# A change to a kernel

A Trainium2 kernel in raw Bass. Each change is traced through the code before it is run; then its result is given, and at the end why.

## The inputs

From the reference program:

~~~python
kernel_name = 'mk_gnn_resnorm_d2_gnn_r16_6e7d3a'
~~~

The reference program's inputs, by name, type and shape:

~~~text
x: float32 [6250, 256]
src: int32 [100000]
dst: int32 [100000]
edge_attr_64: float32 [100000, 64]
L0_gnn_theta_w: float32 [256, 256]
L0_gnn_theta_b: float32 [256]
L0_gnn_phi_w: float32 [256, 256]
L0_gnn_phi_b: float32 [256]
L1_gnn_W_in: float32 [256, 256]
L1_gnn_b_in: float32 [256]
L1_gnn_W_u0: float32 [320, 256]
L1_gnn_b_u0: float32 [256]
L1_gnn_W_u1: float32 [320, 256]
L1_gnn_b_u1: float32 [256]
L1_gnn_W_ro: float32 [256, 256]
L1_gnn_b_ro: float32 [256]
~~~

## The kernel

This version passes the check below.

~~~python
import concourse.bass as bass
from concourse import mybir
from concourse.alu_op_type import AluOpType as ALU
from contextlib import ExitStack
P = 128
NODES, EDGES, D, ED = 6250, 100000, 256, 64
KH = D // P
BODY = 16
TURNS = -(-EDGES // (P * BODY))
STEPS = TURNS * BODY
SLOTS = P * STEPS
CH = 4
NCH = BODY // CH
PAIRS = BODY // 2
BANKS = 4
HALF = BODY // 2
TILES = -(-NODES // P)
GT = 7
GROUPS = TILES // GT
NPAD = TILES * P
ROUNDS = 3
EPS = 1e-5
LOWEST = -3.0e38
FAR = 1 << 20
NONE_LOW, NONE_ZERO, SPARE = SLOTS, SLOTS + 1, SLOTS + 2
QSTEPS = 12
NORM_STEPS = 3 * GT + 2
CONV, IN, NEXT0, NEXT1, OUT = range(5)
assert GROUPS * GT == TILES and TURNS == TILES
def gnn_kernel(nc, a):
    f32, bf16, i32 = mybir.dt.float32, mybir.dt.bfloat16, mybir.dt.int32
    ACT = mybir.ActivationFunctionType
    tables = [nc.dram_tensor(f"table{r}", [NPAD, D], f32, kind="Internal").ap() for r in range(ROUNDS)]
    runs = nc.dram_tensor("runs", [SPARE + P, D], f32, kind="Internal").ap()
    runs_by_part = runs[0:SLOTS, :].rearrange("(p t) f -> p t f", p=P)
    x1T = nc.dram_tensor("x1T", [P, TILES * D], f32, kind="Internal").ap()
    halves = lambda w: w.rearrange("(h k) o -> k h o", h=KH)
    ctx = ExitStack()
    with ctx:
        def sb(name, shape, dt=f32):
            return ctx.enter_context(nc.sbuf_tensor(name, shape, dt))
        def sem(name):
            return ctx.enter_context(nc.semaphore(name))
        x_sb = sb("x_sb", [P, TILES, D])
        hv_sb = sb("hv_sb", [P, TILES, D])
        gath = sb("gath", [P, BODY, D])
        hist = sb("hist", [P, BODY, D])
        he_sb = sb("he_sb", [P, NCH, CH // 2 * P])
        src_sb = sb("src_sb", [P, STEPS], i32)
        dst_i = sb("dst_i", [P, STEPS], i32)
        dst_f = sb("dst_f", [P, STEPS + 1])
        keep = sb("keep", [P, STEPS])
        lift = sb("lift", [P, STEPS])
        idx_ring = sb("idx_ring", [P, BODY], i32)
        end_low = sb("end_low", [P, TILES], i32)
        end_zero = sb("end_zero", [P, TILES], i32)
        fix_from = sb("fix_from", [P, 1], i32)
        fix_to = sb("fix_to", [P, 1], i32)
        fix_rows = sb("fix_rows", [P, D])
        fix_T = sb("fix_T", [P, KH, P])
        lastrow = sb("lastrow", [P, P])
        lastrow_i = sb("lastrow_i", [P, P], i32)
        joins = sb("joins", [P, P])
        joins_lift = sb("joins_lift", [P, P])
        w_theta = sb("w_theta", [P, KH, D])
        w_phi = sb("w_phi", [P, KH, D])
        w_diff = sb("w_diff", [P, KH, D])
        w_in = sb("w_in", [P, KH, D])
        w_inT = sb("w_inT", [P, KH, D])
        w_n0 = sb("w_n0", [P, KH, D])
        w_in_n0 = sb("w_in_n0", [P, KH, D])
        w_n1 = sb("w_n1", [P, KH, D])
        w_ro = sb("w_ro", [P, KH, D])
        w_e = [sb(f"w_e{r}", [P, 2 * D]) for r in range(2)]
        b_in_col = sb("b_in_col", [P, KH])
        b_in_cols = sb("b_in_cols", [P, KH, P])
        b_full = sb("b_full", [P, 5, D])
        b_add = sb("b_add", [P, D])
        b_parts = sb("b_parts", [P, 5, D], bf16)
        rest = sb("rest", [P, 5, D])
        part = [sb(f"part{n}", [P, 5, D], bf16) for n in range(3)]
        row_is = sb("row_is", [P, 3])
        ones_bf = sb("ones_bf", [P, P], bf16)
        none_rows = sb("none_rows", [1, 2 * D])
        ident = sb("ident", [P, P])
        col_no = sb("col_no", [P, P])
        part_no = sb("part_no", [P, 1])
        node_no = sb("node_no", [P, 1])
        bounds = sb("bounds", [P, 2])
        next_i = sb("next_i", [P, 2], i32)
        next_f = sb("next_f", [P, 2])
        onehot = sb("onehot", [P, P])
        above = sb("above", [P, P])
        junk = sb("junk", [P, STEPS])
        counts = sb("counts", [P, 3])
        found = sb("found", [P, 4])
        at_end = sb("at_end", [P, 4])
        back_T = sb("back_T", [P, D])
        stats = sb("stats", [P, GT, nc.vector.BN_STATS_DIM])
        mv = sb("mv", [P, GT, nc.vector.BN_AGGR_DIM])
        std = sb("std", [P, GT])
        rstd = sb("rstd", [P, GT])
        shift = sb("shift", [P, GT])
        eps_col = sb("eps_col", [P, 1])
        work = [gath[:, k, :] for k in range(GT)]
        xT_ring = [gath[:, GT + k, :] for k in range(GT)]
        turned = [hist[:, k, :] for k in range(GT)]
        staged = [hist[:, GT + k, :] for k in range(GT)]
        assert 2 * GT < BODY
        edge_ps = ctx.enter_context(nc.psum_tensor("edge_ps", [P, BANKS, 2 * D], f32))
        side_ps = ctx.enter_context(nc.psum_tensor("side_ps", [P, 4, 2 * D], f32))
        product_ps = [edge_ps[:, k // 2, (k % 2) * D:(k % 2 + 1) * D] for k in range(GT)]
        turned_ps = [side_ps[:, k // 2, (k % 2) * D:(k % 2 + 1) * D] for k in range(GT)]
        tile_pairs = [(k, min(k + 2, GT)) for k in range(0, GT, 2)]
        pair_end = [min(k - k % 2 + 2, GT) for k in range(GT)]
        query_ps = side_ps[:, 0:2, :].rearrange("p b f -> p (b f)")
        back_ps = side_ps[:, 2, 0:D]
        cleared = sem("cleared")
        conv_loaded = sem("conv_loaded")
        w_loaded = sem("w_loaded")
        x_loaded = sem("x_loaded")
        none_written = sem("none_written")
        consts_made = sem("consts_made")
        setup_step = sem("setup_step")
        weights_mult = sem("weights_mult")
        xT_landed = [sem(f"xT_landed{k}") for k in range(GT)]
        staged_written = sem("staged_written")
        waits_met = sem("waits_met")
        idx_ready = sem("idx_ready")
        gathered = [sem(f"gathered{c}") for c in range(NCH)]
        he_loaded = [sem(f"he_loaded{c}") for c in range(NCH)]
        pair_summed = sem("pair_summed")
        state_done = sem("state_done")
        stored = [sem(f"stored{h}") for h in range(2)]
        query = sem("query")
        dst_rows = sem("dst_rows")
        back_loaded = sem("back_loaded")
        back_product = sem("back_product")
        back_kept = sem("back_kept")
        fix_turned = sem("fix_turned")
        fix_scanned = sem("fix_scanned")
        fix_back = sem("fix_back")
        fix_read = sem("fix_read")
        fix_joined = sem("fix_joined")
        fix_written = sem("fix_written")
        row_landed = [sem(f"row_landed{k}") for k in range(GT)]
        tile_made = sem("tile_made")
        norm_step = sem("norm_step")
        std_ready = sem("std_ready")
        normed = sem("normed")
        x1_kept = sem("x1_kept")
        x1T_written = sem("x1T_written")
        tile_turned = sem("tile_turned")
        turned_out = sem("turned_out")
        product = sem("product")
        product_out = sem("product_out")
        conv_loads = [(w_theta[:, :, :], halves(a["theta_wT"])), (w_phi[:, :, :], halves(a["phi_wT"]))]
        weight_loads = [
            (src_sb[:, :], a["src"]), (dst_i[:, :], a["dst"]),
            (next_i[0:P - 1, 0:1], a["dst"][1:P, 0:1]), (next_i[0:P - 1, 1:2], a["dst"][1:P, STEPS - 1:STEPS]),
            (lastrow_i[:, :], a["dst_last"].partition_broadcast(P)),
            (w_inT[:, :, :], halves(a["W_inT"])), (w_n0[:, :, :], halves(a["W_u0"][0:D, :])),
            (b_in_col[:, :], a["b_in"].rearrange("(h k) -> k h", h=KH)),
            (rest[:, CONV, :], a["theta_b"].partition_broadcast(P)), (b_add[:, :], a["phi_b"].partition_broadcast(P)),
            (rest[:, NEXT0, :], a["b_u0"].partition_broadcast(P)),
            (b_full[:, IN, :], a["b_in"].partition_broadcast(P)),
            (b_full[:, NEXT1, :], a["b_u1"].partition_broadcast(P)),
            (b_full[:, OUT, :], a["b_ro"].partition_broadcast(P)),
            (w_in[:, :, :], halves(a["W_in"])), (w_n1[:, :, :], halves(a["W_u1"][0:D, :])),
            (w_ro[:, :, :], halves(a["W_ro"])),
        ] + [(w_e[r][ED * s:ED * (s + 1), D * s:D * (s + 1)], a[f"W_u{r}"][D:D + ED, :])
             for r in range(2) for s in range(2)]
        CLEARS = 3
        setup_at = {}
        def of_tile(t, g, k):
            return t[:, bass.ds(g * GT + k, 1), :].rearrange("p a f -> p (a f)")
        def of_group(t, g):
            return t[:, bass.ds(g * GT, GT), :]
        def wait_turnable(eng, r, g, k):
            if r == 0:
                eng.wait_ge(normed, g * GT + k + 1)
            else:
                eng.wait_ge(tile_made, (r - 1) * TILES + g * GT + k + 1)
        block = ctx.enter_context(nc.Block())
        @block.vector
        def _(dve):
            done = [0]
            V = nc.vector
            def after():
                dve.wait_ge(setup_step, done[0])
            def step(ins):
                ins.then_inc(setup_step, 1)
                done[0] += 1
            dve.sem_inc(state_done, 2 * BANKS)
            dve.sem_inc(query, 1)
            dve.sem_inc(back_kept, 1)
            V.memset(next_i[:, :], FAR).then_inc(cleared, 1)
            V.memset(w_e[0][:, :], 0.0).then_inc(cleared, 1)
            V.memset(w_e[1][:, :], 0.0).then_inc(cleared, 1)
            step(V.memset(none_rows[:, 0:D], LOWEST))
            step(V.memset(none_rows[:, D:], 0.0))
            setup_at["none rows"] = done[0]
            dve.wait_ge(conv_loaded, 16 * len(conv_loads))
            step(V.tensor_tensor(w_diff[:, :, :], w_phi[:, :, :], w_theta[:, :, :], ALU.subtract))
            setup_at["conv weights"] = done[0]
            step(V.memset(hist[:, BODY - 1, :], 0.0))
            step(V.memset(ones_bf[:, :], 1.0))
            step(V.memset(eps_col[:, :], EPS))
            dve.wait_ge(consts_made, 2)
            step(V.tensor_scalar(ident[:, :], col_no[:, :], part_no[:, 0:1], None, ALU.is_equal))
            for n in range(3):
                step(V.tensor_scalar(row_is[:, n:n + 1], part_no[:, :], float(n), None, ALU.is_equal))
            dve.wait_ge(w_loaded, 16 * len(weight_loads))
            for h in range(KH):
                step(V.tensor_copy(b_in_cols[:, h, :], b_in_col[:, h:h + 1].to_broadcast([P, P])))
            setup_at["b_in columns"] = done[0]
            step(V.tensor_copy(dst_f[:, 0:STEPS], dst_i[:, :]))
            step(V.tensor_scalar(dst_f[:, STEPS:], part_no[:, :], float(STEPS), None, ALU.mult))
            step(V.tensor_copy(next_f[:, :], next_i[:, :]))
            step(V.tensor_copy(lastrow[:, :], lastrow_i[:, :]))
            step(V.memset(keep[:, 0:1], 0.0))
            step(V.memset(joins[:, 0:1], 0.0))
            after()
            step(V.tensor_tensor(keep[:, 1:], dst_f[:, 1:STEPS], dst_f[:, 0:STEPS - 1], ALU.is_equal))
            step(V.tensor_tensor(joins[:, 1:], lastrow[:, 1:], lastrow[:, 0:P - 1], ALU.is_equal))
            step(V.tensor_copy(bounds[:, 0:1], dst_f[:, 0:1]))
            step(V.tensor_copy(bounds[:, 1:2], next_f[:, 0:1]))
            after()
            step(V.memset(bounds[0:1, 0:1], 0.0))
            step(V.tensor_scalar(lift[:, :], keep[:, :], 1.0, -LOWEST, ALU.subtract, ALU.mult))
            step(V.tensor_scalar(joins_lift[:, :], joins[:, :], 1.0, -LOWEST, ALU.subtract, ALU.mult))
            step(V.tensor_copy(node_no[:, :], part_no[:, :]))
            after()
            def pick_rows(q, along):
                dve.wait_ge(query, QSTEPS * q + 1)
                V.tensor_scalar(above[:, :], along, bounds[:, 0:1], None, ALU.is_ge).then_inc(query, 1)
                dve.wait_ge(query, QSTEPS * q + 2)
                V.scalar_tensor_tensor(onehot[:, :], along, bounds[:, 1:2], above[:, :], ALU.is_lt,
                                       ALU.mult).then_inc(query, 1)
            def find_ends(q, nodes, at_low, at_zero, by):
                dve.wait_ge(dst_rows, q + 1)
                n = [QSTEPS * q + 3]
                def then(ins):
                    ins.then_inc(query, 1)
                    n[0] += 1
                def earlier():
                    dve.wait_ge(query, n[0])
                then(V.tensor_scalar(junk[:, :], query_ps[:, 0:STEPS], nodes, 0.0, ALU.is_le, ALU.add,
                                     accum_out=counts[:, 0:1]))
                earlier()
                then(V.tensor_scalar(junk[:, :], query_ps[:, 0:STEPS], nodes, 0.0, ALU.is_lt, ALU.add,
                                     accum_out=counts[:, 1:2]))
                then(V.tensor_scalar(counts[:, 2:3], counts[:, 0:1], query_ps[:, STEPS:STEPS + 1], -1.0, ALU.add, ALU.add))
                earlier()
                then(V.tensor_tensor(found[:, 0:1], counts[:, 0:1], counts[:, 1:2], ALU.is_gt))
                for m, (none, at) in enumerate(((NONE_LOW, at_low), (NONE_ZERO, at_zero))):
                    then(V.tensor_scalar(found[:, 1 + m:2 + m], counts[:, 2:3], float(none), None, ALU.subtract))
                earlier()
                for m, (none, at) in enumerate(((NONE_LOW, at_low), (NONE_ZERO, at_zero))):
                    then(V.tensor_scalar(at, found[:, 1 + m:2 + m], found[:, 0:1], float(none), ALU.mult, ALU.add))
                then(V.tensor_scalar(bounds[:, :], bounds[:, :], by, None, ALU.subtract))
                then(V.tensor_scalar(node_no[:, :], node_no[:, :], by, None, ALU.add))
            pick_rows(0, lastrow[:, :])
            find_ends(0, dst_f[:, STEPS - 1:STEPS], at_end[:, 0:1], at_end[:, 1:2], 0.0)
            dve.wait_ge(query, QSTEPS + 1)
            step(V.tensor_copy(fix_from[:, :], at_end[:, 0:1]))
            step(V.tensor_tensor(at_end[:, 2:3], dst_f[:, STEPS - 1:STEPS], next_f[:, 1:2], ALU.not_equal))
            step(V.tensor_scalar(at_end[:, 3:4], part_no[:, :], float(SPARE), None, ALU.add))
            after()
            step(V.tensor_tensor(at_end[:, 0:1], at_end[:, 0:1], at_end[:, 3:4], ALU.subtract))
            after()
            step(V.scalar_tensor_tensor(fix_to[:, :], at_end[:, 0:1], at_end[:, 2:3], at_end[:, 3:4], ALU.mult, ALU.add))
            setup_at["rows to fix"] = done[0]
            dve.wait_ge(weights_mult, 1)
            step(V.tensor_copy(w_in_n0[:, :, :], side_ps[:, 2:4, 0:D]))
            step(V.tensor_tensor(b_full[:, NEXT0, :], side_ps[:, 2, D:], rest[:, NEXT0, :], ALU.add))
            step(V.tensor_tensor(b_full[:, CONV, :], rest[:, CONV, :], b_add[:, :], ALU.add))
            after()
            step(V.tensor_copy(part[0][:, :, :], b_full[:, :, :]))
            after()
            step(V.tensor_tensor(rest[:, :, :], b_full[:, :, :], part[0][:, :, :], ALU.subtract))
            after()
            step(V.tensor_copy(part[1][:, :, :], rest[:, :, :]))
            after()
            step(V.tensor_tensor(rest[:, :, :], rest[:, :, :], part[1][:, :, :], ALU.subtract))
            after()
            step(V.tensor_copy(part[2][:, :, :], rest[:, :, :]))
            step(V.tensor_scalar(b_parts[:, :, :], part[0][:, :, :], row_is[:, 0:1], None, ALU.mult))
            for m in (1, 2):
                after()
                step(V.scalar_tensor_tensor(b_parts[:, :, :], part[m][:, :, :], row_is[:, m:m + 1], b_parts[:, :, :],
                                            ALU.mult, ALU.add))
            setup_at["all"] = done[0]
            def edge_maxima(r, i):
                for j in range(BODY):
                    if r == 0 and j == HALF:
                        pick_rows(i + 1, col_no[:, :])
                    if j % HALF == 0:
                        dve.wait_ge(stored[j // HALF], (r * TURNS + i + 1) * 16)
                    if j % 2 == 0:
                        dve.wait_ge(pair_summed, (r * TURNS + i) * PAIRS + j // 2 + 1 + PAIRS)
                    dve.wait_ge(state_done, (r * TURNS + i) * BODY + j + 2 * BANKS)
                    fresh = lift if r == 0 else keep
                    V.scalar_tensor_tensor(hist[:, j, :], hist[:, (j - 1) % BODY, :], fresh[:, bass.ds(i * BODY + j, 1)],
                                           edge_ps[:, (j // 2) % BANKS, (j % 2) * D:(j % 2 + 1) * D],
                                           ALU.add if r == 0 else ALU.mult, ALU.max).then_inc(state_done, 1)
                if r == 0:
                    find_ends(i + 1, node_no[:, 0:1], end_low[:, bass.ds(i, 1)], end_zero[:, bass.ds(i, 1)], float(P))
                if r < 2:
                    dve.wait_ge(back_product, r * TILES + i + 2)
                    V.tensor_copy(hv_sb[:, bass.ds(i, 1), :].rearrange("p a f -> p (a f)"), back_ps).then_inc(back_kept, 1)
            def join_runs(r):
                dve.wait_ge(fix_turned, r + 1)
                for h in range(KH):
                    V.tensor_tensor_scan(fix_T[:, h, :], (joins_lift if r == 0 else joins)[:, :],
                                         side_ps[:, 0, h * P:(h + 1) * P], 0.0,
                                         ALU.add if r == 0 else ALU.mult, ALU.max).then_inc(fix_scanned, 1)
                dve.wait_ge(fix_back, r + 1)
                dve.wait_ge(fix_read, 16 * (r + 1))
                V.tensor_tensor(fix_rows[:, :], side_ps[:, 1, 0:D], fix_rows[:, :], ALU.max).then_inc(fix_joined, 1)
            def norm_factors(n, g, tiles, summed):
                base = NORM_STEPS * (n * GROUPS + g)
                for k in range(GT):
                    summed(k).then_inc(norm_step, 1)
                    dve.wait_ge(norm_step, base + 2 * k + 1)
                    V.bn_stats(stats[:, k, :], tiles[k]).then_inc(norm_step, 1)
                dve.wait_ge(norm_step, base + 2 * GT)
                dve.sem_inc(waits_met, 1)
                for k in range(GT):
                    V.bn_aggr(mv[:, k, :], stats[:, k, :]).then_inc(norm_step, 1)
                dve.wait_ge(std_ready, n * GROUPS + g + 1)
                V.reciprocal(rstd[:, :], std[:, :]).then_inc(norm_step, 1)
                dve.wait_ge(norm_step, base + 3 * GT + 1)
                V.scalar_tensor_tensor(shift[:, :], mv[:, :, 0:1].rearrange("p k o -> p (k o)"), -1.0, rstd[:, :], ALU.mult,
                                       ALU.mult).then_inc(norm_step, 1)
            def conv_sums(g):
                def summed(k):
                    dve.wait_ge(row_landed[k], 16 * (g + 1))
                    dve.wait_ge(turned_out, g * GT + k + 1)
                    if k == 0:
                        dve.wait_ge(x1_kept, 16 * (g + 1))
                    return V.scalar_tensor_tensor(work[k], of_tile(hv_sb, g, k), 0.0, of_tile(x_sb, g, k), ALU.max, ALU.add)
                norm_factors(0, g, work, summed)
            def copy_tiles(r, g):
                for k in range(GT):
                    dve.wait_ge(row_landed[k], 16 * (r * GROUPS + g + 1))
                    dve.wait_ge(turned_out, r * TILES + g * GT + k + 1)
                    V.tensor_copy(work[k], of_tile(hv_sb, g, k)).then_inc(tile_made, 1)
            def out_sums(g):
                def summed(k):
                    dve.wait_ge(product, ROUNDS * TILES + g * GT + pair_end[k] + GT)
                    if k == 0:
                        dve.wait_ge(staged_written, 16 * (ROUNDS * GROUPS + g))
                    return V.scalar_tensor_tensor(staged[k], product_ps[k], 0.0, of_tile(x_sb, g, k), ALU.max, ALU.add)
                norm_factors(1, g, staged, summed)
            for r in range(ROUNDS):
                with dve.Fori(0, TURNS) as i:
                    edge_maxima(r, i)
                join_runs(r)
                if r == 0:
                    dve.wait_ge(x_loaded, 16)
                    with dve.Fori(0, GROUPS) as g:
                        conv_sums(g)
                if r == 1:
                    with dve.Fori(0, GROUPS) as g:
                        copy_tiles(1, g)
                if r == 2:
                    copy_tiles(2, 0)
                    with dve.Fori(0, GROUPS - 1) as g:
                        copy_tiles(2, g + 1)
                        out_sums(g)
                    out_sums(GROUPS - 1)
        @block.sync
        def _(sp):
            for h in range(2):
                sp.sem_inc(stored[h], 16)
            sp.sem_inc(x1_kept, 16)
            sp.sem_inc(x1T_written, 16)
            for to, of in conv_loads:
                sp.dma_start(to, of).then_inc(conv_loaded, 16)
            sp.wait_ge(cleared, CLEARS)
            for to, of in weight_loads:
                with nc.allow_non_contiguous_dma("small layouts"):
                    sp.dma_start(to, of).then_inc(w_loaded, 16)
            def write_table(r, g):
                sp.wait_ge(product_out, (r * GROUPS + g + 1) * GT + GT)
                sp.dma_start(tables[r][bass.ds(g * GT * P, GT * P), :].rearrange("(k p) f -> p k f", p=P),
                             hist[:, GT:2 * GT, :]).then_inc(staged_written, 16)
            def store_runs(r, i):
                for h in range(2):
                    sp.wait_ge(state_done, (r * TURNS + i) * BODY + (h + 1) * HALF + 2 * BANKS)
                    sp.dma_start(runs_by_part[:, bass.ds(i * BODY + h * HALF, HALF), :],
                                 hist[:, h * HALF:(h + 1) * HALF, :]).then_inc(stored[h], 16)
            def keep_x1(g):
                sp.wait_ge(normed, (g + 1) * GT)
                sp.dma_start(of_group(x_sb, g), gath[:, 0:GT, :]).then_inc(x1_kept, 16)
                sp.wait_ge(turned_out, (g + 1) * GT + GT)
                sp.dma_start(x1T[:, bass.ds(g * GT * D, GT * D)],
                             hist[:, 0:GT, :].rearrange("p k f -> p (k f)")).then_inc(x1T_written, 16)
            with sp.Fori(0, GROUPS) as g:
                write_table(0, g)
            sp.wait_ge(setup_step, setup_at["none rows"])
            sp.dma_start(runs[NONE_LOW:NONE_ZERO + 1, :].rearrange("a f -> (a f)").unsqueeze(0),
                         none_rows[:, :]).then_inc(none_written, 16)
            sp.dma_start(x_sb[:, :, :], a["x"].rearrange("(t p) f -> p t f", p=P)).then_inc(x_loaded, 16)
            with sp.Fori(0, TURNS) as i:
                store_runs(0, i)
            with sp.Fori(0, GROUPS) as g:
                keep_x1(g)
                write_table(1, g)
            with sp.Fori(0, TURNS) as i:
                store_runs(1, i)
            with sp.Fori(0, GROUPS) as g:
                write_table(2, g)
            with sp.Fori(0, TURNS) as i:
                store_runs(2, i)
            with sp.Fori(0, GROUPS - 1) as g:
                sp.wait_ge(normed, (GROUPS + g + 1) * GT)
                sp.dma_start(a["out"][bass.ds(g * GT * P, GT * P), :].rearrange("(k p) f -> p k f", p=P),
                             hist[:, GT:2 * GT, :]).then_inc(staged_written, 16)
            first, full = (GROUPS - 1) * GT * P, GT - 1
            sp.wait_ge(normed, 2 * TILES)
            sp.dma_start(a["out"][first:first + full * P, :].rearrange("(k p) f -> p k f", p=P),
                         hist[:, GT:GT + full, :]).then_inc(staged_written, 16)
            left = NODES - first - full * P
            sp.dma_start(a["out"][NODES - left:NODES, :], staged[full][0:left, :]).then_inc(staged_written, 16)
            sp.wait_ge(staged_written, 16 * ((ROUNDS + 1) * GROUPS + 1))
        @block.gpsimd
        def _(pool):
            nc.gpsimd.iota(col_no[:, :], [[1, P]], base=0, channel_multiplier=0,
                           allow_small_or_imprecise_dtypes=True).then_inc(consts_made, 1)
            nc.gpsimd.iota(part_no[:, :], [[0, 1]], base=0, channel_multiplier=1,
                           allow_small_or_imprecise_dtypes=True).then_inc(consts_made, 1)
            with pool.Fori(0, GROUPS) as g:
                for k in range(GT):
                    pool.wait_ge(product, g * GT + k + 1)
                    pool.dma_start(xT_ring[k], a["xT"][:, bass.ds((g * GT + k) * D, D)]).then_inc(xT_landed[k], 16)
            def gather_edges(r, i):
                for c in range(NCH):
                    if c % (NCH // 2) == 0:
                        pool.wait_ge(idx_ready, (r * TURNS + i) * 2 + c // (NCH // 2) + 1)
                    pool.wait_ge(pair_summed, (r * TURNS + i) * PAIRS + (c + 1) * CH // 2)
                    pool.sem_inc(waits_met, 1)
                    for j in range(c * CH, (c + 1) * CH):
                        pool.indirect_dma_start(gath[:, j, :], None, tables[r],
                                                bass.IndirectOffsetOnAxis(idx_ring[:, j:j + 1], 0)).then_inc(gathered[c], 16)
            def join_partitions(r):
                for h in range(2):
                    pool.wait_ge(stored[h], 16 * (TURNS * (r + 1) + 1))
                if r == 0:
                    pool.wait_ge(setup_step, setup_at["rows to fix"])
                pool.indirect_dma_start(fix_rows[:, :], None, runs[0:SLOTS, :],
                                        bass.IndirectOffsetOnAxis(fix_from[:, 0:1], 0)).then_inc(fix_read, 16)
                pool.wait_ge(fix_joined, r + 1)
                pool.indirect_dma_start(runs, bass.IndirectOffsetOnAxis(fix_to[:, 0:1], 0), fix_rows[:, :],
                                        None).then_inc(fix_written, 16)
            def add_maxima(r):
                pool.wait_ge(fix_written, 16 * (r + 1))
                pool.wait_ge(back_kept, (r + 1) * TILES + 1 if r < 2 else 2 * TILES + 1)
                if r == 0:
                    pool.wait_ge(none_written, 16)
                    pool.wait_ge(query, QSTEPS * (TILES + 1) + 1)
                for t in range(TILES):
                    if t >= GT:
                        pool.wait_ge(row_landed[t % GT], 16 * (r * GROUPS + t // GT))
                    rows = (end_low if r == 0 else end_zero)[:, t:t + 1]
                    pool.indirect_dma_start(hv_sb[:, t, :], None, runs[0:SPARE, :], bass.IndirectOffsetOnAxis(rows, 0),
                                            compute_op=ALU.add).then_inc(row_landed[t % GT], 16)
            for r in range(ROUNDS):
                pool.wait_ge(staged_written, 16 * GROUPS * (r + 1))
                with pool.Fori(0, TURNS) as i:
                    gather_edges(r, i)
                join_partitions(r)
                add_maxima(r)
        @block.scalar
        def _(act):
            act.sem_inc(turned_out, GT)
            act.sem_inc(product_out, GT)
            def stage(r, g):
                for k, end in tile_pairs:
                    act.wait_ge(product, r * TILES + g * GT + end + GT)
                    if k == 0 and not (r == 0 and isinstance(g, int)):
                        act.wait_ge(staged_written, 16 * (r * GROUPS + g))
                    nc.scalar.copy(hist[:, GT + k:GT + end, :].rearrange("p k f -> p (k f)"),
                                   edge_ps[:, k // 2, 0:(end - k) * D]).then_inc(product_out, end - k)
            def feed_edges(r, i):
                for c in range(NCH):
                    act.wait_ge(pair_summed, (r * TURNS + i) * PAIRS + (c + 1) * CH // 2)
                    if r > 0:
                        act.dma_start(he_sb[:, c, :], a["he"][:, bass.ds((i * NCH + c) * (CH // 2) * P, CH // 2 * P)]
                                      ).then_inc(he_loaded[c], 16)
                    if c % 2 == 1:
                        j = (c - 1) * CH
                        nc.scalar.copy(idx_ring[:, j:j + 2 * CH], src_sb[:, bass.ds(i * BODY + j, 2 * CH)]
                                       ).then_inc(idx_ready, 1)
                if r < 2:
                    act.wait_ge(back_product, r * TILES + i + 1)
                    act.dma_start(back_T[:, :], (a["xT"] if r == 0 else x1T)[:, bass.ds(i * D, D)]).then_inc(back_loaded, 16)
            def turn_out(r, g):
                for k, end in tile_pairs:
                    act.wait_ge(tile_turned, r * TILES + g * GT + end)
                    act.wait_ge(product, r * TILES + g * GT + end + GT)
                    if r == 0 and k == 0:
                        act.wait_ge(x1T_written, 16 * (g + 1))
                    nc.scalar.copy(hist[:, k:end, :].rearrange("p k f -> p (k f)"),
                                   side_ps[:, k // 2, 0:(end - k) * D]).then_inc(turned_out, end - k)
            def layer_norm(n, g, tiles):
                act.wait_ge(norm_step, NORM_STEPS * (n * GROUPS + g) + 3 * GT)
                nc.scalar.activation(std[:, :], mv[:, :, 1:2].rearrange("p k o -> p (k o)"), ACT.Sqrt,
                                     bias=eps_col[:, 0:1]).then_inc(std_ready, 1)
                act.wait_ge(norm_step, NORM_STEPS * (n * GROUPS + g + 1))
                for k in range(GT):
                    nc.scalar.activation(tiles[k], tiles[k], ACT.Identity, bias=shift[:, k:k + 1],
                                         scale=rstd[:, k:k + 1]).then_inc(normed, 1)
            stage(0, 0)
            with act.Fori(1, GROUPS) as g:
                stage(0, g)
            act.wait_ge(w_loaded, 16 * len(weight_loads))
            with act.Fori(0, TURNS) as i:
                feed_edges(0, i)
            layer_norm(0, 0, work)
            turn_out(0, 0)
            with act.Fori(1, GROUPS) as g:
                layer_norm(0, g, work)
                stage(1, g - 1)
                turn_out(0, g)
            stage(1, GROUPS - 1)
            act.wait_ge(x1T_written, 16 * (GROUPS + 1))
            with act.Fori(0, TURNS) as i:
                feed_edges(1, i)
            with act.Fori(0, GROUPS) as g:
                turn_out(1, g)
                stage(2, g)
            with act.Fori(0, TURNS) as i:
                feed_edges(2, i)
            turn_out(2, 0)
            with act.Fori(0, GROUPS - 1) as g:
                turn_out(2, g + 1)
                layer_norm(1, g, staged)
            layer_norm(1, GROUPS - 1, staged)
        @block.tensor
        def _(pe):
            T = nc.tensor
            pe.sem_inc(pair_summed, PAIRS)
            pe.sem_inc(product, GT)
            pe.sem_inc(back_product, 1)
            def linear(to, left, right, bias=None):
                for h in range(KH):
                    last = T.matmul(to, left[:, h * P:(h + 1) * P], right[:, h, :], start=(h == 0),
                                    stop=(bias is None and h == KH - 1))
                if bias is not None:
                    last = T.matmul(to, ones_bf[:, :], b_parts[:, bias, :], start=False, stop=True)
                return last
            pe.wait_ge(setup_step, setup_at["conv weights"])
            with pe.Fori(0, GROUPS) as g:
                for k in range(GT):
                    pe.wait_ge(xT_landed[k], 16 * g + 16)
                    pe.wait_ge(product_out, g * GT + pair_end[k])
                    linear(product_ps[k], xT_ring[k], w_diff).then_inc(product, 1)
            def pick(q):
                pe.wait_ge(query, QSTEPS * q + 3)
                for lo, hi in ((0, 2 * D), (2 * D, STEPS + 1)):
                    last = T.matmul(query_ps[:, lo:hi], onehot[:, :], dst_f[:, lo:hi], start=True, stop=True)
                last.then_inc(dst_rows, 1)
            pick(0)
            pe.wait_ge(setup_step, setup_at["b_in columns"])
            for m in range(KH):
                for h in range(KH):
                    T.matmul(side_ps[:, 2 + m, 0:D], w_inT[:, h, m * P:(m + 1) * P], w_n0[:, h, :], start=(h == 0),
                             stop=(h == KH - 1))
            for h in range(KH):
                last = T.matmul(side_ps[:, 2, D:], b_in_cols[:, h, :], w_n0[:, h, :], start=(h == 0), stop=(h == KH - 1))
            last.then_inc(weights_mult, 1)
            def messages(r, i):
                for c in range(NCH):
                    if r > 0:
                        pe.wait_ge(he_loaded[c], 16 * ((r - 1) * TURNS + i + 1))
                    for q in range(c * CH // 2, (c + 1) * CH // 2):
                        pe.wait_ge(state_done, ((r * TURNS + i) * PAIRS + q + 1) * 2)
                        bank = edge_ps[:, q % BANKS, :]
                        if r > 0:
                            at = (q % (CH // 2)) * P
                            T.matmul(bank, he_sb[:, c, at:at + P], w_e[r - 1][:, :], start=True, stop=False)
                        if q == c * CH // 2:
                            pe.wait_ge(gathered[c], 16 * CH * (r * TURNS + i + 1))
                        T.matmul(bank, ident[:, :], gath[:, 2 * q:2 * q + 2, :].rearrange("p s f -> p (s f)"),
                                 start=(r == 0), stop=True).then_inc(pair_summed, 1)
                    if c == 1 and r < 2:
                        pe.wait_ge(back_loaded, 16 * (r * TILES + i + 1))
                        pe.wait_ge(back_kept, r * TILES + i + 1)
                        linear(back_ps, back_T, w_theta if r == 0 else w_in,
                               CONV if r == 0 else IN).then_inc(back_product, 1)
                if r == 0:
                    pick(i + 1)
            def turn(r, g):
                for k in range(GT):
                    wait_turnable(pe, r, g, k)
                    pe.wait_ge(turned_out, r * TILES + g * GT + pair_end[k])
                    for h in range(KH):
                        last = T.transpose(turned_ps[k][:, h * P:(h + 1) * P], work[k][:, h * P:(h + 1) * P], ident[:, :])
                    last.then_inc(tile_turned, 1)
            def multiply(r, g):
                for k in range(GT):
                    pe.wait_ge(turned_out, r * TILES + g * GT + k + 1 + GT)
                    if r < 2:
                        pe.wait_ge(product_out, (r + 1) * TILES + g * GT + pair_end[k])
                    elif not (isinstance(g, int) and g == 0):
                        pe.wait_ge(norm_step, NORM_STEPS * (GROUPS + g - 1) + 2 * pair_end[k] - 1)
                    linear(product_ps[k], turned[k], (w_in_n0, w_n1, w_ro)[r],
                           (NEXT0, NEXT1, OUT)[r]).then_inc(product, 1)
            for r in range(ROUNDS):
                if r == 0:
                    pe.wait_ge(setup_step, setup_at["all"])
                pe.wait_ge(product_out, (r + 1) * TILES + GT)
                with pe.Fori(0, TURNS) as i:
                    messages(r, i)
                pe.wait_ge(state_done, (r + 1) * STEPS + 2 * BANKS)
                if r == 0:
                    pe.wait_ge(query, QSTEPS * (TILES + 1) + 1)
                for h in range(KH):
                    last = T.transpose(side_ps[:, 0, h * P:(h + 1) * P], hist[:, BODY - 1, h * P:(h + 1) * P], ident[:, :])
                last.then_inc(fix_turned, 1)
                pe.wait_ge(fix_scanned, KH * (r + 1))
                for h in range(KH):
                    last = T.transpose(side_ps[:, 1, h * P:(h + 1) * P], fix_T[:, h, :], ident[:, :])
                last.then_inc(fix_back, 1)
                pe.wait_ge(fix_joined, r + 1)
                if r < 2:
                    with pe.Fori(0, GROUPS) as g:
                        turn(r, g)
                        multiply(r, g)
                else:
                    turn(2, 0)
                    multiply(2, 0)
                    with pe.Fori(1, GROUPS) as g:
                        turn(2, g)
                        multiply(2, g)
def kernel(x, src, dst, edge_attr_64, L0_gnn_theta_w, L0_gnn_theta_b, L0_gnn_phi_w, L0_gnn_phi_b, L1_gnn_W_in,
           L1_gnn_b_in, L1_gnn_W_u0, L1_gnn_b_u0, L1_gnn_W_u1, L1_gnn_b_u1, L1_gnn_W_ro, L1_gnn_b_ro):
    import numpy as np
    import concourse.bacc as bacc
    from concourse.bass_utils import run_bass_kernel_spmd
    def pad(v, n, fill=0):
        v = np.asarray(v)
        return np.concatenate([v, np.full((n - v.shape[0],) + v.shape[1:], fill, v.dtype)])
    x_pad = pad(x, NPAD)
    dst_pad = pad(dst, SLOTS, NPAD).reshape(P, STEPS)
    he = pad(edge_attr_64, SLOTS).reshape(P, STEPS // 2, 2, ED)
    arrays = {
        "x": x_pad,
        "xT": x_pad.reshape(TILES, P, KH, P).transpose(3, 0, 2, 1).reshape(P, TILES * D),
        "src": pad(src, SLOTS).reshape(P, STEPS),
        "dst": dst_pad,
        "dst_last": dst_pad[:, STEPS - 1],
        "he": he.transpose(2, 3, 1, 0).reshape(P, STEPS // 2 * P),
        "theta_wT": np.asarray(L0_gnn_theta_w).T, "theta_b": L0_gnn_theta_b,
        "phi_wT": np.asarray(L0_gnn_phi_w).T, "phi_b": L0_gnn_phi_b,
        "W_in": L1_gnn_W_in, "W_inT": np.asarray(L1_gnn_W_in).T, "b_in": L1_gnn_b_in,
        "W_u0": L1_gnn_W_u0, "b_u0": L1_gnn_b_u0, "W_u1": L1_gnn_W_u1, "b_u1": L1_gnn_b_u1,
        "W_ro": L1_gnn_W_ro, "b_ro": L1_gnn_b_ro,
    }
    nc = bacc.Bacc("TRN2", target_bir_lowering=False, num_devices=1)
    given, aps = {}, {}
    for name, v in arrays.items():
        v = np.ascontiguousarray(v)
        given[f"in_{name}"] = v
        aps[name] = nc.dram_tensor(f"in_{name}", v.shape, mybir.dt.from_np(v.dtype), kind="ExternalInput").ap()
    aps["out"] = nc.dram_tensor("out_nodes", [NODES, D], mybir.dt.float32, kind="ExternalOutput").ap()
    gnn_kernel(nc, aps)
    return run_bass_kernel_spmd(nc, [given], core_ids=[0]).results[0]["out_nodes"]
~~~

## The check

Each version is built for the chip and then run in the instruction-level simulator with its race detector on. The run must end, and the outputs must be finite and agree with the reference within bounds. A version can fail by a data race, a semaphore race, a deadlock, NaN or inf, wrong values, a read of memory that it has not written, or a refusal by the build. The simulator fills memory that was never written with NaN and refuses most reads of bytes that still belong to an earlier tile.

## Change 1, to the kernel above

~~~diff
--- before.py
+++ after.py
@@ -104,6 +104,7 @@
         eps_col = sb("eps_col", [P, 1])
         work = [gath[:, k, :] for k in range(GT)]
         xT_ring = [gath[:, GT + k, :] for k in range(GT)]
+        normal = [gath[:, GT + k, :] for k in range(GT)]
         turned = [hist[:, k, :] for k in range(GT)]
         staged = [hist[:, GT + k, :] for k in range(GT)]
         assert 2 * GT < BODY
@@ -178,7 +179,7 @@
             return t[:, bass.ds(g * GT, GT), :]
         def wait_turnable(eng, r, g, k):
             if r == 0:
-                eng.wait_ge(normed, g * GT + k + 1)
+                eng.wait_ge(normed, g * GT + k + 1 + GT)
             else:
                 eng.wait_ge(tile_made, (r - 1) * TILES + g * GT + k + 1)
         block = ctx.enter_context(nc.Block())
@@ -318,7 +319,7 @@
                 dve.wait_ge(fix_back, r + 1)
                 dve.wait_ge(fix_read, 16 * (r + 1))
                 V.tensor_tensor(fix_rows[:, :], side_ps[:, 1, 0:D], fix_rows[:, :], ALU.max).then_inc(fix_joined, 1)
-            def norm_factors(n, g, tiles, summed):
+            def norm_factors(n, g, tiles, summed, between=None):
                 base = NORM_STEPS * (n * GROUPS + g)
                 for k in range(GT):
                     summed(k).then_inc(norm_step, 1)
@@ -328,6 +329,8 @@
                 dve.sem_inc(waits_met, 1)
                 for k in range(GT):
                     V.bn_aggr(mv[:, k, :], stats[:, k, :]).then_inc(norm_step, 1)
+                if between:
+                    between()
                 dve.wait_ge(std_ready, n * GROUPS + g + 1)
                 V.reciprocal(rstd[:, :], std[:, :]).then_inc(norm_step, 1)
                 dve.wait_ge(norm_step, base + 3 * GT + 1)
@@ -336,11 +339,11 @@
             def conv_sums(g):
                 def summed(k):
                     dve.wait_ge(row_landed[k], 16 * (g + 1))
-                    dve.wait_ge(turned_out, g * GT + k + 1)
-                    if k == 0:
-                        dve.wait_ge(x1_kept, 16 * (g + 1))
+                    dve.wait_ge(normed, g * GT + k + 1)
                     return V.scalar_tensor_tensor(work[k], of_tile(hv_sb, g, k), 0.0, of_tile(x_sb, g, k), ALU.max, ALU.add)
-                norm_factors(0, g, work, summed)
+                norm_factors(0, g, work, summed, None if isinstance(g, int) else lambda: keep_normed(g - 1))
+            def keep_normed(g):
+                V.tensor_copy(of_group(x_sb, g), gath[:, GT:2 * GT, :]).then_inc(x1_kept, 1)
             def copy_tiles(r, g):
                 for k in range(GT):
                     dve.wait_ge(row_landed[k], 16 * (r * GROUPS + g + 1))
@@ -349,8 +352,7 @@
             def out_sums(g):
                 def summed(k):
                     dve.wait_ge(product, ROUNDS * TILES + g * GT + pair_end[k] + GT)
-                    if k == 0:
-                        dve.wait_ge(staged_written, 16 * (ROUNDS * GROUPS + g))
+                    dve.wait_ge(normed, (GROUPS + g) * GT + k + 1)
                     return V.scalar_tensor_tensor(staged[k], product_ps[k], 0.0, of_tile(x_sb, g, k), ALU.max, ALU.add)
                 norm_factors(1, g, staged, summed)
             for r in range(ROUNDS):
@@ -358,9 +360,12 @@
                     edge_maxima(r, i)
                 join_runs(r)
                 if r == 0:
-                    dve.wait_ge(x_loaded, 16)
-                    with dve.Fori(0, GROUPS) as g:
+                    dve.wait_ge(x_loaded, 16 * TILES)
+                    conv_sums(0)
+                    with dve.Fori(1, GROUPS) as g:
                         conv_sums(g)
+                    dve.wait_ge(normed, TILES + GT)
+                    keep_normed(GROUPS - 1)
                 if r == 1:
                     with dve.Fori(0, GROUPS) as g:
                         copy_tiles(1, g)
@@ -374,7 +379,6 @@
         def _(sp):
             for h in range(2):
                 sp.sem_inc(stored[h], 16)
-            sp.sem_inc(x1_kept, 16)
             sp.sem_inc(x1T_written, 16)
             for to, of in conv_loads:
                 sp.dma_start(to, of).then_inc(conv_loaded, 16)
@@ -387,13 +391,14 @@
                 sp.dma_start(tables[r][bass.ds(g * GT * P, GT * P), :].rearrange("(k p) f -> p k f", p=P),
                              hist[:, GT:2 * GT, :]).then_inc(staged_written, 16)
             def store_runs(r, i):
+                if r == 0:
+                    sp.dma_start(x_sb[:, bass.ds(i, 1), :].rearrange("p a f -> p (a f)"),
+                                 a["x"][bass.ds(i * P, P), :]).then_inc(x_loaded, 16)
                 for h in range(2):
                     sp.wait_ge(state_done, (r * TURNS + i) * BODY + (h + 1) * HALF + 2 * BANKS)
                     sp.dma_start(runs_by_part[:, bass.ds(i * BODY + h * HALF, HALF), :],
                                  hist[:, h * HALF:(h + 1) * HALF, :]).then_inc(stored[h], 16)
-            def keep_x1(g):
-                sp.wait_ge(normed, (g + 1) * GT)
-                sp.dma_start(of_group(x_sb, g), gath[:, 0:GT, :]).then_inc(x1_kept, 16)
+            def write_x1T(g):
                 sp.wait_ge(turned_out, (g + 1) * GT + GT)
                 sp.dma_start(x1T[:, bass.ds(g * GT * D, GT * D)],
                              hist[:, 0:GT, :].rearrange("p k f -> p (k f)")).then_inc(x1T_written, 16)
@@ -402,11 +407,10 @@
             sp.wait_ge(setup_step, setup_at["none rows"])
             sp.dma_start(runs[NONE_LOW:NONE_ZERO + 1, :].rearrange("a f -> (a f)").unsqueeze(0),
                          none_rows[:, :]).then_inc(none_written, 16)
-            sp.dma_start(x_sb[:, :, :], a["x"].rearrange("(t p) f -> p t f", p=P)).then_inc(x_loaded, 16)
             with sp.Fori(0, TURNS) as i:
                 store_runs(0, i)
             with sp.Fori(0, GROUPS) as g:
-                keep_x1(g)
+                write_x1T(g)
                 write_table(1, g)
             with sp.Fori(0, TURNS) as i:
                 store_runs(1, i)
@@ -415,15 +419,15 @@
             with sp.Fori(0, TURNS) as i:
                 store_runs(2, i)
             with sp.Fori(0, GROUPS - 1) as g:
-                sp.wait_ge(normed, (GROUPS + g + 1) * GT)
+                sp.wait_ge(normed, (GROUPS + g + 1) * GT + GT)
                 sp.dma_start(a["out"][bass.ds(g * GT * P, GT * P), :].rearrange("(k p) f -> p k f", p=P),
-                             hist[:, GT:2 * GT, :]).then_inc(staged_written, 16)
+                             gath[:, GT:2 * GT, :]).then_inc(staged_written, 16)
             first, full = (GROUPS - 1) * GT * P, GT - 1
-            sp.wait_ge(normed, 2 * TILES)
+            sp.wait_ge(normed, 2 * TILES + GT)
             sp.dma_start(a["out"][first:first + full * P, :].rearrange("(k p) f -> p k f", p=P),
-                         hist[:, GT:GT + full, :]).then_inc(staged_written, 16)
+                         gath[:, GT:GT + full, :]).then_inc(staged_written, 16)
             left = NODES - first - full * P
-            sp.dma_start(a["out"][NODES - left:NODES, :], staged[full][0:left, :]).then_inc(staged_written, 16)
+            sp.dma_start(a["out"][NODES - left:NODES, :], normal[full][0:left, :]).then_inc(staged_written, 16)
             sp.wait_ge(staged_written, 16 * ((ROUNDS + 1) * GROUPS + 1))
         @block.gpsimd
         def _(pool):
@@ -468,6 +472,8 @@
                                             compute_op=ALU.add).then_inc(row_landed[t % GT], 16)
             for r in range(ROUNDS):
                 pool.wait_ge(staged_written, 16 * GROUPS * (r + 1))
+                if r == 1:
+                    pool.wait_ge(x1_kept, GROUPS)
                 with pool.Fori(0, TURNS) as i:
                     gather_edges(r, i)
                 join_partitions(r)
@@ -476,6 +482,7 @@
         def _(act):
             act.sem_inc(turned_out, GT)
             act.sem_inc(product_out, GT)
+            act.sem_inc(normed, GT)
             def stage(r, g):
                 for k, end in tile_pairs:
                     act.wait_ge(product, r * TILES + g * GT + end + GT)
@@ -509,8 +516,10 @@
                 nc.scalar.activation(std[:, :], mv[:, :, 1:2].rearrange("p k o -> p (k o)"), ACT.Sqrt,
                                      bias=eps_col[:, 0:1]).then_inc(std_ready, 1)
                 act.wait_ge(norm_step, NORM_STEPS * (n * GROUPS + g + 1))
-                for k in range(GT):
-                    nc.scalar.activation(tiles[k], tiles[k], ACT.Identity, bias=shift[:, k:k + 1],
+                if n == 1:
+                    act.wait_ge(staged_written, 16 * (ROUNDS * GROUPS + g))
+                for k in range(GT):
+                    nc.scalar.activation(normal[k], tiles[k], ACT.Identity, bias=shift[:, k:k + 1],
                                          scale=rstd[:, k:k + 1]).then_inc(normed, 1)
             stage(0, 0)
             with act.Fori(1, GROUPS) as g:
@@ -551,17 +560,19 @@
                 if bias is not None:
                     last = T.matmul(to, ones_bf[:, :], b_parts[:, bias, :], start=False, stop=True)
                 return last
-            pe.wait_ge(setup_step, setup_at["conv weights"])
-            with pe.Fori(0, GROUPS) as g:
-                for k in range(GT):
-                    pe.wait_ge(xT_landed[k], 16 * g + 16)
-                    pe.wait_ge(product_out, g * GT + pair_end[k])
-                    linear(product_ps[k], xT_ring[k], w_diff).then_inc(product, 1)
             def pick(q):
                 pe.wait_ge(query, QSTEPS * q + 3)
                 for lo, hi in ((0, 2 * D), (2 * D, STEPS + 1)):
                     last = T.matmul(query_ps[:, lo:hi], onehot[:, :], dst_f[:, lo:hi], start=True, stop=True)
                 last.then_inc(dst_rows, 1)
+            def first_tables(g):
+                for k in range(GT):
+                    pe.wait_ge(xT_landed[k], 16 * g + 16)
+                    pe.wait_ge(product_out, g * GT + pair_end[k])
+                    linear(product_ps[k], xT_ring[k], w_diff).then_inc(product, 1)
+            pe.wait_ge(setup_step, setup_at["conv weights"])
+            with pe.Fori(0, GROUPS // 2) as g:
+                first_tables(g)
             pick(0)
             pe.wait_ge(setup_step, setup_at["b_in columns"])
             for m in range(KH):
@@ -571,6 +582,8 @@
             for h in range(KH):
                 last = T.matmul(side_ps[:, 2, D:], b_in_cols[:, h, :], w_n0[:, h, :], start=(h == 0), stop=(h == KH - 1))
             last.then_inc(weights_mult, 1)
+            with pe.Fori(GROUPS // 2, GROUPS) as g:
+                first_tables(g)
             def messages(r, i):
                 for c in range(NCH):
                     if r > 0:
@@ -597,7 +610,8 @@
                     wait_turnable(pe, r, g, k)
                     pe.wait_ge(turned_out, r * TILES + g * GT + pair_end[k])
                     for h in range(KH):
-                        last = T.transpose(turned_ps[k][:, h * P:(h + 1) * P], work[k][:, h * P:(h + 1) * P], ident[:, :])
+                        last = T.transpose(turned_ps[k][:, h * P:(h + 1) * P],
+                                           (normal if r == 0 else work)[k][:, h * P:(h + 1) * P], ident[:, :])
                     last.then_inc(tile_turned, 1)
             def multiply(r, g):
                 for k in range(GT):
~~~

### Trace

**Step 1. Hunks in order.**
- `normal` names gath slots 7..13, the bytes of `xT_ring`.
- `wait_turnable` for r=0 gains `+ GT`.
- `norm_factors` gains `between`, run after `bn_aggr`.
- `conv_sums` drops its `turned_out` and `x1_kept` waits and waits on `normed`. `keep_normed` is a DVE copy of gath 7..13 into x_sb, with x1_kept +1.
- `out_sums` drops `staged_written` for `normed`.
- The DVE round 0 waits x_loaded 16*49, peels group 0 and ends with a final copy.
- SP loses the x1_kept seed, loads x one tile per turn, loses the x1 DMA, and writes outputs from gath.
- Pool waits x1_kept 7 before round 1.
- ACT seeds normed with 7, waits `staged_written` when n is 1, and writes `normal`.
- PE splits the first-table loop into groups 0..2 and 3..6 around `pick(0)` and the weight products, and transposes `normal` in round 0.

**Step 2. Counts of `normed`.** The seed is 7. After tile k of group g in the first norm the value is 7+7g+k+1.
- PE waits `g * GT + k + 1 + GT`: 8 for the first tile, 56 for the last of group 6. These match.
- `conv_sums(g)` waits `g * GT + k + 1`. At g=0 this is 1..7, met by the seed. At g=1, k=0 it is 8, which is group 0 tile 0 done. At g=6, k=6 it is 49, group 5 tile 6.
- `out_sums(g)` waits `(GROUPS + g) * GT + k + 1`: at g=0, 50..56, all of the first norm; at g=1, k=0, 57, the first tile of the second.
- SP waits `(GROUPS + g + 1) * GT + GT`, 63 for g=0, and finally 105 = 7+98.

Every value counts ACT increments alone. The Trainium skill states that ScalarE's queue is strict FIFO, so value k+1 names tile k.

**Step 3. May `work[k]` be overwritten without `turned_out`?** Round 0 transposes now take `(normal if r == 0 else work)[k]`, so PE does not read work there. The remaining readers are ACT, closed by the `normed` wait, and `bn_stats` on DVE, closed by `wait_ge(norm_step, base + 2 * GT)` of the previous group. For group 0, the old gather data was read by PE before pair_summed, which DVE waited on in the edge loop.

**Step 4. Who reads `normal` when ACT rewrites it?** There are two readers per group in round 0.

PE transposes of group g-1: the ACT order is `layer_norm(0, g)`, `stage(1, g - 1)`, `turn_out(0, g)`. Before layer_norm(0,1) comes turn_out(0,0), waiting tile_turned 2, 4, 6, 7. Before layer_norm(0,g), tile_turned has reached 7g. That reader is finished.

DVE `keep_normed(g - 1)`: it runs inside conv_sums(g), before the reciprocal and before the `shift` instruction. ACT waits `norm_step` at 23(g+1), whose last increment is on `shift`. The copy itself increments only x1_kept, so is its completion implied? `shift` waits for the reciprocal, which sits behind the copy in the DVE queue. The skill gives VectorE a strict FIFO queue; its warning about missing waits concerns a later DVE read of fresh data. Here the copy is a reader, and ACT writes only after two later DVE instructions have completed. The order holds.

For g=0, the slots held gathered rows; PE finished them before `fix_turned`, which DVE waits on before the sums.

**Step 5. Does `keep_normed(g-1)` read finished data?** conv_sums(g) at k=6 waits 7g+7, exactly the value after group g-1's last tile. At g=1 that is 14. The last copy follows `wait_ge(normed, TILES + GT)` = 56.

Its writes into x_sb group g-1: conv_sums(g-1) read them, and later `norm_step` waits cover those reads. conv_sums(g) reads another group. The x loads are complete at 784 = 16*49; that wait is for the total over every load, so partial increments from several DMAs in flight cannot satisfy it.

out_sums in round 2 reads x_sb on the same engine, without a wait on x1_kept by DVE. The path is: pool waits x1_kept 7, gathers, gathered reaches PE, pair_summed reaches DVE in the round 1 edges. That carries the completion.

**Step 6. Round 1 gathers over gath.** They need normal free of DVE, PE and ACT. `pool.wait_ge(x1_kept, GROUPS)` covers DVE: seven increments of 1, no seed left. The preceding staged_written wait at 224 covers table 1, hence product, turned_out, transposes and normed. Reads of `work` by ACT are inside normed. No other line waits on x1_kept, so the removed seed strands nothing.

**Step 7. Second norm.** ACT reads staged (hist 7..13) and writes gath 7..13. Round 2 edge gathers in these slots are consumed before DVE reaches out_sums. `copy_tiles` uses 0..6 only, so there is no overlap. Reuse by output DMA: for g, `staged_written` >= 16*(21+g). At g=0 it is 336, all tables; at g=1, 352, the first output landed; at g=6, 432, the sixth. SP issues each later output DMA only after a `normed` count that ACT reaches behind this wait, so the threshold is met by no other increment.

Is `staged` free at g=0 without its old wait? Table 2 DMAs finished before pool began round 2, and hist stores of the last turn are behind `stored`, fix_read and DVE's own wait. Later groups have ACT as the only foreign reader, closed by normed. The last 106 rows come from normal[6], group 6.

`rstd` and `shift`: each group's reciprocal follows seven normed waits for the previous group, so ACT has read them.

**Step 8. Split first tables: deadlock?** PE does groups 0..2, then `pick(0)` needs query 3: seed 1 plus two from DVE. DVE needs conv_loaded, consts_made, w_loaded. SP issues those loads before write_table, and pool makes the iotas before its loop. None depends on groups 3..6. `b_in columns` comes before pick_rows on DVE. DVE then waits dst_rows 1 and weights_mult 1, both issued before the second loop. ACT and SP merely stall in group 3, pool in group 4.

Banks: first_tables uses edge_ps; pick uses side_ps banks 0 and 1; weights use 2 and 3, read by DVE while PE writes only edge_ps. The next PE write of side_ps follows `setup_at["all"]`. The counts in the second loop use absolute g from 3, so xT_landed 64 at g=3 is right.

**Step 9. Cycles in the norm loops.** DVE group g needs normed of g-1; ACT layer_norm g needs norm_step of g. ACT stage(1,g-1) needs PE multiply g-1, which needs turn_out g-1, earlier on ACT. In round 2, DVE iteration g needs turn_out(2,g) and layer_norm(1,g-1), both in ACT iteration g-1 or before. No loop closes.

**Step 10. Operands.** `keep_normed` is an fp32 SBUF copy [128, 7, 256] with one input, and the x_sb slice matches the earlier DMA target. The x tile load is [128, 256] with rows i*128, up to 6272 = NPAD. `g - 1` starts from 0. No buffer is added.

**Step 11. Weighing.** No fault was found. The riskiest access is ACT's write of `normal` against the DVE copy still reading it, closed by `act.wait_ge(norm_step, NORM_STEPS * (n * GROUPS + g + 1))` together with DVE queue order. The forecast is that it passes.

Verdict before the run: it passes the check (chance of passing: 88 in 100).

### Result

The version passed the check.

## Why change 1 passed

A near version failed with a data race:

~~~text
RaceCondition: Single-core race (core 0)
WRITE(gath) without proper synchronization with prior op READ(gath) which is DVE instruction #1649, but this WRITE is only synchronized with DVE instructions through #1648. The current op is SDMA packets on SWDGE queue 0 (qPoolDynamic) engines 0,1,2,3,4,5,6,7,8,9,10,11,12,13,14,15 (#891 on engine 0).
Prior Instruction I-582 : DVE TensorCopy wait:S[normed]>=56 out=[dt.float32@x_sb_set+10752:[[12544, 128], [1, 1792]]] in=[dt.float32@gath_set+1792:[[4096, 128], [1, 1792]]]  update:S[x1_kept]++1
[cut]
~~~

From that version to this one:

~~~diff
--- before.py
+++ after.py
@@ -473,4 +473,6 @@
             for r in range(ROUNDS):
                 pool.wait_ge(staged_written, 16 * GROUPS * (r + 1))
+                if r == 1:
+                    pool.wait_ge(x1_kept, GROUPS)
                 with pool.Fori(0, TURNS) as i:
                     gather_edges(r, i)
~~~

The fragile point is the end of round 0. `keep_normed(GROUPS - 1)` makes DVE read gath slots 7 to 13 into x_sb. Round 1's Pool gathers then overwrite those slots through `gath[:, j, :]`.

Pool's other early waits do not contain that read. `staged_written` at 224 shows that table 1 is written, which needs `normed`, the transposes and the products, but not the copy. `pair_summed` is already 400 after round 0, and slots 7 to 13 in turn 0 need at most 400. `idx_ready` comes from ACT.

In this version `pool.wait_ge(x1_kept, GROUPS)` orders it: the semaphore has no seed, one DVE increment per copy and seven copies, so 7 means that the last has completed. Later rounds inherit the order.

The near version differs only by lacking this wait. Its message names the pair: the DVE TensorCopy with `wait:S[normed]>=56`, reading `gath_set+1792` (7 × 256) for 1792 elements, and a qPoolDynamic write ordered only through DVE #1648, when the copy is #1649. The message supplies the rule: a write needs synchronization with the prior read. That the Pool write is a round 1 gather is likely, from the code.

Within the norm loop, ACT's rewrite of `normal` is ordered by its `norm_step` wait together with DVE queue order. A chip effect was not run.

The trace in hindsight. Step 6 decided it: it asked whether `normal` is free before the round 1 gathers and closed that with `pool.wait_ge(x1_kept, GROUPS)`, the line whose absence raced. Step 11 ranked another access as riskiest, ACT's write against the copy; the near run shows the Pool gather as the one left open without the wait. The recount agrees: 8 and 56 for PE, 50 to 57 for `out_sums`, 63 and 105 for SP, 784 for x, 224, 336, 352 and 432 for `staged_written`, 23 norm steps, 106 last rows. The pass settles, for the simulator, the DVE copy against ACT in step 4, the split table loop in step 8 and the loop order in step 9.

To carry over. When a DMA copy out of a shared buffer becomes a compute-engine copy, check that the next phase's writer waits on something that proves the last copy complete; waits on sibling results, here the written table, need not include it.
